# A change to a kernel

A Trainium2 kernel in raw Bass. Each change is traced through the code before it is run; then its result is given, and at the end why.

## The inputs

From the reference program:

~~~python
kernel_name = 'mk_gnn_preln_d2_gnn_r8_89a80f'
~~~

The reference program's inputs, by name, type and shape:

~~~text
x: float32 [6250, 64]
src: int32 [206250]
dst: int32 [206250]
edge_attr_64: float32 [206250, 64]
edge_weight: float32 [206250]
L0_gnn_W1: float32 [128, 64]
L0_gnn_b1: float32 [64]
L0_gnn_W2: float32 [64, 64]
L0_gnn_b2: float32 [64]
L0_gnn_U1: float32 [128, 64]
L0_gnn_c1: float32 [64]
L0_gnn_U2: float32 [64, 64]
L0_gnn_c2: float32 [64]
~~~

## The kernel

This version passes the check below. Parts that the changes do not touch are left out, as marked.

~~~python
from contextlib import ExitStack
import concourse.bass as bass
from concourse import mybir
ALU = mybir.AluOpType
ACT = mybir.ActivationFunctionType
F32 = mybir.dt.float32
I32 = mybir.dt.int32
BF16 = mybir.dt.bfloat16
F16 = mybir.dt.float16
AX_X = mybir.AxisListType.X
ds = bass.ds
P = 128
# ... lines 13 to 18 left out
NP = 125
BLK = 5
CN = NP * BLK
BC = BLK * D
# ... lines 23 to 27 left out
SLACK = 31.0
# ... lines 29 to 38 left out
RAW = 4
# ... lines 40 to 95 left out
def build(nc, x, src, dst, edge_attr, edge_weight, w1, b1, w2, b2, u1, c1, u2, c2, out):
# ... lines 97 to 99 left out
    CHUNKS = NB // BLK
    FULL = E // GE
    GROUPS = FULL + 1
# ... lines 103 to 116 left out
    SUMMED = [min(GROUPS, -int(-(CN * (c + 1) + SLACK) // per_group) + 1) for c in range(CHUNKS)]
    READY = [SUMMED[c] + 6 for c in range(CHUNKS)]
# ... lines 119 to 126 left out
    def updating(s):
        return any(SUMMED[c] <= s < SUMMED[c] + GAP for c in range(CHUNKS))
# ... lines 129 to 167 left out
    assert SUMMED[FINAL] == GROUPS and SUMMED[FINAL - 1] + GAP + 2 <= GROUPS and ready_for(BATCHES - 1)
# ... lines 169 to 192 left out
    with ExitStack() as ctx:
# ... lines 194 to 209 left out
        sq_all = sb("sq", [P, 2 * BC])
# ... lines 211 to 297 left out
        HELD_END = HELD + (EARLY - RAW - IN_H2) * ROWS
        assert RAW * ROWS <= LATE * QUAD * CW + 2 * QCOLS and IN_H2 * ROWS <= NB * D and ROWS <= 2 * BC
        assert HELD_END <= N + W - WB and EARLY > RAW + IN_H2 >= BOTH > RAW and BOTH % RING == 0
        def flat_rows(g):
            if g < RAW:
                return late_all[:, g * ROWS:(g + 1) * ROWS]
            if g < RAW + IN_H2:
                return h2_all[:, (g - RAW) * ROWS:(g - RAW + 1) * ROWS]
            at = N + HELD + (g - RAW - IN_H2) * ROWS
# ... lines 307 to 340 left out
        mid_bank = pair[1][:, 1, :]
        sum_bank = mid_bank[:, 2 * QCOLS:2 * QCOLS + 2 * W]
        build_pair = [pair[2], pair[3]]
        assert max(SPLIT * NP, BC, 2 * QCOLS) <= 2 * QCOLS and 2 * QCOLS + 2 * W <= 512
# ... lines 345 to 356 left out
        def tall(slot):
            return pair[2][0:NP, slot, 0:BC]
# ... lines 359 to 472 left out
        def chunked(t, c):
            return t[:, ds(c * BC, BC)]
# ... lines 475 to 513 left out
        def _(sp):
# ... lines 515 to 554 left out
            def load_late(n, c, q, fresh):
                if n == 0:
                    sp.wait_ge(pre_made, RAW)
# ... lines 558 to 664 left out
        def _(pool):
# ... lines 666 to 697 left out
            def fast_gather(g):
# ... lines 699 to 704 left out
                gather(x if g < RAW else table1, g, rows_of(g))
# ... lines 706 to 714 left out
            for g in range(RAW):
# ... lines 716 to 719 left out
            for g in range(RAW, BOTH):
# ... lines 721 to 738 left out
        def _(act):
# ... lines 740 to 751 left out
            act.dma_start(idx[:, 1:RAW, :], src[0:(RAW - 1) * GE].rearrange("(g p t) -> p g t", p=P, t=T)
# ... lines 753 to 780 left out
            def keep_sources():
                for j in range(4):
                    keep(j, idx, RAW if j < 2 else 0)
# ... lines 784 to 843 left out
            def relu_g(c, half):
# ... lines 845 to 847 left out
                of = final_g[half] if c == FINAL else mid_bank
# ... lines 849 to 865 left out
            def fast_groups():
# ... lines 867 to 871 left out
                for s in range(GROUPS):
                    if s < GROUPS:
# ... lines 874 to 876 left out
                        if s + 1 < RAW:
                            square_raw(s + 1)
                        for j in range(2, T // 2):
                            keep_tiles(s, j)
                            if s + 1 < RAW and j == 2:
                                root_raw(s + 1)
                        if s + 1 < RAW:
# ... lines 884 to 894 left out
                    for c in range(CHUNKS):
                        if s == SUMMED[c]:
                            relu_g(c, 0)
                        if s == SUMMED[c] + 1:
                            relu_g(c, 1)
                        if s == SUMMED[c] + 2:
                            clear_sums(c)
                        if s == SUMMED[c] + 3:
                            square(2)(c, 0)
                        if s == SUMMED[c] + 4:
# ... lines 905 to 951 left out
        def _(pe):
# ... lines 953 to 1068 left out
            def halves_before(g):
                return sum(min(max(g - at, 0), 2) for at in SUMMED)
            def updates_before(g):
                return sum(at + 2 < g for at in SUMMED)
# ... lines 1073 to 1108 left out
            def late_products(s, first, upto):
                joined = late_joined(s, first, upto)
                for i in range(first, upto, 2 if joined else 1):
                    n, c, q = LATE_AT[s][i]
                    if i == first:
                        wait_count(pe, late_kept, n)
                        wait_count(pe, x1_made, sum(SUMMED[k] < s for k in range(CHUNKS)))
# ... lines 1116 to 1125 left out
                    for h in range(BLK - 1):
                        pe.matmul(half_of(mid_bank, h)[:, at:at + many * QCOLS],
                                  h2[:, (c * BLK + h) * D:(c * BLK + h + 1) * D], held[:, :, h, :],
                                  start=(h < 2), stop=False)
                    for k in range(2):
                        to = half_of(mid_bank, k)[:, at:at + many * QCOLS].rearrange("p (s c) -> p s c", s=many)
# ... lines 1132 to 1142 left out
            def make_g(c, half):
                cols = (0, SPLIT * NP) if half == 0 else (SPLIT * NP, CN)
                to = final_g[half] if c == FINAL else mid_bank
# ... lines 1146 to 1148 left out
                elif half == 0:
                    wait_count(pe, late_kept, late_by(SUMMED[c]))
                    pe.wait_ge(acc_added, min(SUMMED[c] + 1, GROUPS))
                    wait_count(pe, x1_made, c)
                else:
                    pe.wait_ge(g_staged, 2 * c + 1)
                    pe.wait_ge(acc_added, min(SUMMED[c] + 2, GROUPS))
# ... lines 1156 to 1160 left out
            def make_up(c):
                pe.wait_ge(g_staged, 2 * c + 2)
                pe.wait_ge(acc_added, min(SUMMED[c] + 3, GROUPS))
                to = final_up if c == FINAL else mid_bank
# ... lines 1165 to 1168 left out
            def fast_groups():
# ... lines 1170 to 1174 left out
                for s in range(GROUPS):
                    if s < GROUPS:
                        for t in range(4):
                            build_tile(s, t)
                        if RAW <= s + 1 < GROUPS:
# ... lines 1180 to 1189 left out
                        if s + 1 < RAW:
# ... lines 1191 to 1203 left out
                    for c in range(CHUNKS):
                        if s == SUMMED[c]:
                            make_g(c, 0)
                        if s == SUMMED[c] + 1:
                            make_g(c, 1)
                        if s == SUMMED[c] + 2:
# ... lines 1210 to 1246 left out
            def turn_sums(c):
                pe.wait_ge(acc2_added, LAST_BATCH[c] + 1)
                wait_count(pe, out_staged, c)
                for b in range(BLK):
                    n0 = c * CN + b * NP
                    last = pe.matmul(mid_bank[0:NP, b * D:(b + 1) * D], acc_wide[:, n0:n0 + NP], twice[:, :],
# ... lines 1253 to 1320 left out
        def _(dve):
# ... lines 1322 to 1506 left out
            def add_fast(g):
                slot = g % TWO
                if g >= RAW:
                    gathered_wait(dve, g, g % RING, 0)
                else:
                    dve.wait_ge(q_made, g + 1)
                of = q_bank.rearrange("p (t f) -> p t f", f=D)
                if g < RAW:
                    dve.tensor_copy(pre[:, slot, :, :], of).then_inc(pre_made, 1)
                else:
                    dve.tensor_tensor(pre[:, slot, :, :], rows_of(g), of, ALU.add).then_inc(pre_made, 1)
            def centre_raw(g):
                of = rows_of(g)
                gathered_wait(dve, g, g % RING, 0)
                dve.tensor_reduce(e_sum[:, :], of, AX_X, ALU.add).then_inc(raw_dve, 1)
                dve.wait_ge(raw_dve, after_raw(RAW_DVE, "summed", g))
                dve.tensor_scalar(e_mean[:, :], e_sum[:, :], 1.0 / D, None, ALU.mult).then_inc(raw_dve, 1)
                dve.wait_ge(raw_dve, after_raw(RAW_DVE, "mean", g))
                dve.tensor_tensor(of, of, spread(e_mean[:, :], D), ALU.subtract).then_inc(raw_dve, 1)
            def variance_raw(g):
                dve.wait_ge(raw_act, after_raw(RAW_ACT, "sq", g))
                dve.tensor_reduce(e_var[:, :], sq_all[:, 0:ROWS].rearrange("p (t f) -> p t f", f=D), AX_X,
                                  ALU.add).then_inc(raw_dve, 1)
            def normalise_raw(g):
                of = rows_of(g)
                dve.wait_ge(raw_act, after_raw(RAW_ACT, "std", g))
                dve.reciprocal(e_rstd[:, :], e_std[:, :]).then_inc(raw_dve, 1)
                dve.wait_ge(raw_dve, after_raw(RAW_DVE, "rstd", g))
                dve.scalar_tensor_tensor(out=of, in0=of, scalar=0.0, in1=spread(e_rstd[:, :], D), op0=ALU.max,
                                         op1=ALU.mult).then_inc(raw_dve, 1)
            def make_hot(g):
                dve.tensor_tensor(hot[:, g % TWO, :, :], iota_bc, over_window(rel[:, g, :]),
                                  ALU.is_equal).then_inc(hot_made, 1)
            def add_sums(g):
                start = dve.value_load(base_row[0:1, g:g + 1], min_val=0, max_val=N)
                to, count = sums1[:, ds(start, W)], nodes[DEG:DEG + 1, ds(start, W)]
                wait_step(dve, group_done, g)
                wait_step(dve, acc_added, g - 1)
                dve.tensor_tensor(to, to, sum_bank[:, 0:W], ALU.add)
                dve.tensor_tensor(count, count, sum_bank[DEG:DEG + 1, W:2 * W], ALU.add).then_inc(acc_added, 1)
            def sum_hot(g):
                wait_step(dve, hot_made, g)
                dve.tensor_reduce(hot_sum[:, g % TWO, :], hot[:, g % TWO, :, :].rearrange("p t w -> p w t"), AX_X,
                                  ALU.add).then_inc(hot_summed, 1)
            def make_quad(q):
                g, t = q // 2, q % 2 * 4
                def keys_of(u):
                    return dve.tensor_scalar(hot_key[q % 2][:, u, :], iota_key[:, :], key[:, g, t + u:t + u + 1], None,
                                             ALU.is_equal)
                dve.tensor_tensor(hot_eq[q % 2], iota_lo[:, :, :], over(lo[:, g, t:t + 4], P),
                                  ALU.is_equal).then_inc(eq_made, 1)
                wait_count(dve, pair_built, 2 * (q - 1))
                for k in range(PARTS):
                    keys_of(k)
                    if k == 0:
                        dve.wait_ge(eq_made, q + 1)
                    dve.tensor_tensor(hot_w[q % 2][k], hot_eq[q % 2], over(part[k][:, g, t:t + 4], P), ALU.mult)
                keys_of(PARTS).then_inc(quad_made, 1)
            def add_up(c, up):
                wait_step(dve, up_made, c)
                dve.tensor_tensor(chunked(x_all, c), chunked(x_all, c), up, ALU.add).then_inc(x1_made, 1)
                wait_step(dve, x1_made, c)
            def stage_h2(c, slot):
                normalise(2, c, chunked(row_all, c), h2_staged)
            def keep_late(s, first, upto):
                for i in range(first, upto):
                    n, c, q = LATE_AT[s][i]
                    if i == first:
                        dve.wait_ge(late_done, n + upto - first)
                    at = late_place(s, i) * QCOLS
                    to, of = late_sum[n % BACK], mid_bank[:, at:at + QCOLS]
                    if LATE_FRONT[n] is not None or ready_for(2 * q):
                        dve.wait_ge(late_back[n % BACK], 16 * back_loads(n))
                        dve.tensor_tensor(to, of, to, ALU.add).then_inc(late_kept, 1)
                    else:
                        if n >= BACK:
                            dve.wait_ge(late_stored[n % BACK], 16 * (n // BACK))
                        dve.tensor_copy(to, of).then_inc(late_kept, 1)
            def fast_groups():
                centre_raw(0)
                make_quad(0)
                variance_raw(0)
# ... lines 1589 to 1598 stand in the diff
                    if s == EARLY + 8:
                        dve.wait_ge(sums_cleared, 8)
                    if s < GROUPS:
                        sum_hot(s)
                    many = len(LATE_AT.get(s - 1, []))
                    keep_late(s - 1, 1 if many == 3 else 0, many)
                    for q in (2 * s + 2, 2 * s + 3):
                        if q < 2 * GROUPS:
                            make_quad(q)
                        if q % 2 == 0 and s + 1 < RAW:
                            variance_raw(s + 1)
# ... lines 1610 to 1615 stand in the diff
                            centre(2)(c, 0)
                        if s == SUMMED[c] + 4:
                            variance(2)(c, 0)
                        if s == SUMMED[c] + 5:
                            stage_h2(c, 0)
                add_sums(GROUPS - 1)
                add_up(FINAL, final_up[0:NP, 0:BC])
                centre(2)(FINAL, 0)
                variance(2)(FINAL, 0)
                stage_h2(FINAL, 0)
                many = len(LATE_AT[GROUPS - 1])
                keep_late(GROUPS - 1, 1 if many == 3 else 0, many)
            def keep_u(q):
                many = groups_of(q)
                dve.wait_ge(piece_used, FIRST_PIECE[q + 1])
                dve.wait_ge(s_loaded[q % SLOTS], 16 * (q // SLOTS + 1))
                if q == 0:
                    dve.wait_ge(pads_cleared, 1)
                wait_count(dve, u_turned, q - 1)
                dve.tensor_tensor(u_side[:, q % 2, 0:many * D].rearrange("p (g c) -> p g c", g=many)[:, :, 0:GC],
                                  end_bank[q % 2][:, 0:many * GC].rearrange("p (g c) -> p g c", g=many),
                                  s_back[:, q % SLOTS, 0:many * GC].rearrange("p (g c) -> p g c", g=many),
                                  ALU.add).then_inc(u_kept, 1)
            def place(b):
                wide_by = 2 * WB if b == 0 else WB
                if b == 0:
                    dve.wait_ge(off_shifted, 1)
                wait_count(dve, f_made, b - 3)
                dve.tensor_scalar(place_hot[:, b % 4, 0:wide_by], iota[:, 0:wide_by], node_off[:, b:b + 1], None,
                                  ALU.is_equal).then_inc(place_made, 1)
            def put(b):
                dve.wait_ge(f_made, b + 1)
                wait_count(dve, acc2_added, b)
                if b == 0:
                    last = acc_wide[:, N + W - WB:N + W]
                    dve.tensor_tensor(last, last, add_bank[0][:, 0:WB], ALU.add)
                first, at = (0, WB) if b == 0 else (window(b), 0)
                to, of = acc_wide[:, first:first + WB], add_bank[b % 2][:, at:at + WB]
                dve.tensor_tensor(to, to, of, ALU.add).then_inc(acc2_added, 1)
            def fast_end():
                dve.wait_ge(pair_built, TILES // 2)
                dve.memset(bld[:, 768:768 + 4 * P], 0.0).then_inc(pads_cleared, 1)
                dve.wait_ge(cols_kept, 1)
                dve.tensor_scalar(node_off[D:P, 0:1], node_off[D:P, 0:1], float(SHIFT), None,
                                  ALU.add).then_inc(off_shifted, 1)
                dve.wait_ge(acc2_cleared, CHUNKS)
                for i in range(ENDS + 3):
                    if i < ENDS:
                        keep_u(i)
                    for b in batches_of(i - 2):
                        put(b)
                    for b in batches_of(i):
                        place(b)
                    for c in range(CHUNKS):
                        if i == LAST_BATCH[c] // 2 + 3:
                            dve.wait_ge(a_turned, c + 1)
                            dve.tensor_tensor(chunked(x_all, c), chunked(x_all, c), mid_bank[0:NP, 0:BC],
                                              ALU.add).then_inc(out_staged, 1)
            def windows(acc, m, g, done, weigh):
                n0 = (g + done) * WINDOWS
                dve.tensor_copy(key_now[:, :], at_group(rel, g)).then_inc(key_moved, 1)
                moved0 = (g + done) * (WINDOWS + 1)
                with dve.Fori(0, WINDOWS) as k:
                    dve.wait_ge(key_moved, moved0 + k + 1)
                    dve.tensor_tensor(hot[:, 0, :, :], iota_bc, over_window(key_now[:, :]),
                                      ALU.is_equal).then_inc(whot_made, 1)
                    dve.wait_ge(whot_made, n0 + k + 1)
                    if weigh:
                        dve.tensor_tensor(hot[:, 0, :, :], hot[:, 0, :, :], over_window(at_group(wgt_by_row, g)),
                                          ALU.mult).then_inc(whot_weighed, 1)
                    dve.tensor_scalar(key_now[:, :], key_now[:, :], -float(W), None,
                                      ALU.add).then_inc(key_moved, 1)
                    dve.wait_ge(wseg_made, n0 + k + 1)
                    to = acc[:, ds(k * W, W)]
                    dve.tensor_tensor(to, to, pair[3][0:m, 0, 0:W], ALU.add).then_inc(wacc_added, 1)
                    dve.wait_ge(wacc_added, n0 + k + 1)
            def slow1(g, place):
                add_product(g, place, pair[place % TWO][:, 1, :])
                windows(acc1, D + 1, g, 0, False)
                dve.wait_ge(group_done, g + 1)
            def slow2(g, slot):
                windows(acc2, D, g, GROUPS, True)
                dve.wait_ge(group_done, g + 1 + GROUPS)
            def slow_up(c, slot):
                add_up(c, tall(slot))
# ... lines 1701 to 1736 left out
~~~

## The check

Each version is built for the chip and then run in the instruction-level simulator with its race detector on. The run must end, and the outputs must be finite and agree with the reference within bounds. A version can fail by a data race, a semaphore race, a deadlock, NaN or inf, wrong values, a read of memory that it has not written, or a refusal by the build. The simulator fills memory that was never written with NaN and refuses most reads of bytes that still belong to an earlier tile. The race detector takes semaphore waits and drains, with what follows from them, as order. Queue order serves between TensorE's matmuls and transposes, except in the row-tile case below; on another engine it does not order a compute instruction's write after an earlier compute instruction's read, whatever the distance. It also counts as data races, when nothing orders them, two engines on one PSUM bank and 32-partition quadrant, reads included; two matmuls from different row tiles of one tiling mode into one bank and quadrant; and two Pool instructions in which different Q7 cores both read or both write the same 16 partitions, the cores being counted from each operand's start partition. A wait on an engine's compute instruction covers its earlier compute instructions. Most reads of SBUF or PSUM bytes last written under another tensor's name are refused, padding included.

## Change 1, to the kernel above

~~~diff
--- before.py
+++ after.py
@@ -1589,10 +1589,11 @@
                 normalise_raw(0)
                 make_quad(1)
                 for s in range(GROUPS):
-                    if 1 <= s <= GROUPS:
+                    if 1 <= s < RAW:
                         add_sums(s - 1)
+                    if s < RAW:
+                        add_fast(s)
                     if s < GROUPS:
-                        add_fast(s)
                         make_hot(s)
                     if s + 1 < RAW:
                         centre_raw(s + 1)
@@ -1610,6 +1611,9 @@
                             normalise_raw(s + 1)
                         if q % 2 == 0 and len(LATE_AT.get(s, [])) == 3:
                             keep_late(s, 0, 1)
+                        if q % 2 == 0 and RAW <= s + 1 < GROUPS:
+                            add_sums(s)
+                            add_fast(s + 1)
                     for c in range(CHUNKS):
                         if s == SUMMED[c] + 3:
                             add_up(c, mid_bank[0:NP, 0:BC])
~~~

### Trace

1. Diff, in order.
Hunk 1: the top-of-trip `add_sums(s - 1)` now runs only for `1 <= s < RAW` (s = 1..3), and the top-of-trip `add_fast(s)` only for s = 0..3. `make_hot(s)` stays.
Hunk 2: in the `q` loop, at `q = 2s+2`, after `keep_late(s, 0, 1)`, it adds `add_sums(s)` and `add_fast(s + 1)` when `RAW <= s + 1 < GROUPS`, so for s = 3..GROUPS-2.
Touched: `sum_bank` (part of `mid_bank`), `base_row`, `sums1`, `nodes`, `rows_of(g)`, `pre`, `q_bank`; semaphores `group_done`, `acc_added`, `gathered`, `pre_made`. No new buffer or shape.

2. Is each call made exactly once, in order?
`add_sums`: 0, 1, 2 at the top of s = 1, 2, 3; then 3 in trip 3, 4 in trip 4, up to GROUPS-2 in trip GROUPS-2; GROUPS-1 by the line after the loop.
`add_fast`: 0..3 at the top, then 4 in trip 3, up to GROUPS-1 in trip GROUPS-2.
`wait_step(dve, acc_added, g - 1)` still sees ascending g. The counts agree; nothing is lost or doubled.

3. Do the operands stay legal? The moved instructions are unchanged VectorE operations with one PSUM input each (`sum_bank`, or `of` of `q_bank`), which the Trainium skill's PSUM page allows. That closes.

4. New Vector order in a trip s >= 4: `make_hot(s)`, `sum_hot(s)`, `keep_late(s-1)`, `make_quad(2s+2)`, `keep_late(s,0,1)`, `add_sums(s)`, `add_fast(s+1)`, `make_quad(2s+3)`, then the `CHUNKS` block with `add_up`, `centre`, `variance`, `stage_h2`.
Before, `add_sums(s)` stood at the top of trip s+1, after both `make_quad(2s+3)` and `add_up` of trip s. Each is a candidate for something `group_done` needs.

5. Does group s need quad 2s+3? `make_quad` sets `g, t = q // 2, q % 2 * 4`, so group s uses quads 2s and 2s+1. Quad 2s+1 is made in trip s-1 (or before the loop for s = 0). Quad 2s+3 belongs to group s+1. `make_quad(2s+2)` waits `pair_built` at 2(2s+1) = 4s+2, which is the two pairs of each quad up to 2s. No cycle here.

6. Does group s need `add_up` of trip s? `add_sums(s)` begins with `wait_step(dve, group_done, g)`, the sums of group s, which land in `sum_bank = mid_bank[:, 2 * QCOLS:...]`.
The Tensor side has, in trip at+2 with at = `SUMMED[c]`, its branch `if s == SUMMED[c] + 2`; its body is left out, but `make_up(c)` waits `acc_added` at `SUMMED[c] + 3` and writes `to = final_up if c == FINAL else mid_bank`. For c < FINAL the update therefore sits in `mid_bank`.
Vector takes it out in trip at+3: `if s == SUMMED[c] + 3: add_up(c, mid_bank[0:NP, 0:BC])`, which ends in `.then_inc(x1_made, 1)`.

7. May Tensor write group at+3's sums before that read? Both are in one bank, and partitions 0..124 touch all four quadrants. The Trainium skill's PSUM page says that a TensorE write and a VectorE read of one bank and quadrant at once is `PSUM_COLLISION`. So a wait must stand between.
The printed helper gives it: `updates_before(g)` returns `sum(at + 2 < g for at in SUMMED)`. For g = at+3 it already counts chunk c; for g = at+2 it does not. With `halves_before(g)` it has the form of a count of mid-bank users to be drained before group g.
The call sites are left out. No printed Vector signal can stand in: `hot_made`, `pre_made` and the quads of group at+3 are all given before `add_up(c)`.

8. Could the sums of group at+3 be issued a trip later on Tensor? `make_g(c, 0)`, in trip `SUMMED[c]`, waits `acc_added` at `SUMMED[c] + 1`, so group s's sums precede the end of Tensor trip s. No lag is available to save it.

9. Trace trip s = at+3 for a chunk c < FINAL.
Vector reaches `add_sums(at+3)` at q = 2s+2 and waits for `group_done` of group at+3. Tensor, before those sums, waits for `x1_made` to reach c+1. That increment comes from `add_up(c)`, which Vector issues only after the q loop of this same trip. Each waits on the other for ever.
Before the change Vector ran `add_up(c)` at the end of trip at+3 and `add_sums(at+3)` at the top of at+4, which is free of the cycle.

10. Does that trip occur with the new condition? The assertion `SUMMED[FINAL - 1] + GAP + 2 <= GROUPS` puts a non-final chunk inside the loop; at+3 < GROUPS-1 if GAP is at least 3, which the update's span (at to at+2) suggests.
`s + 1 >= RAW` holds, since at+4 >= 4 for any at >= 0. The first non-final chunk meets it.

11. Remaining places: `add_fast(s+1)` writes `pre` slot `(s+1) % 2` earlier, but after `group_done` of s; its `q_bank` producer lines are left out. It comes behind the blocked wait anyway.

12. Weighing: counts and operands hold. The moved `add_sums(s)` stands ahead of `add_up` in trips `SUMMED[c] + 3`, while the sums it waits for must follow that `add_up` through `mid_bank`. The cycle holds on every schedule. The forecast is a deadlock; the one unseen link is the call site of `updates_before`.

Verdict before the run: it deadlocks (chance of passing: 6 in 100).

### Result

The version deadlocked.

~~~text
DeadlockException: Deadlock detected!
simulate(): machine quiescent with 48 timeline(s) still parked — deadlock:
  core 0 I-18899: parked on SemWait { wait: SyncWait { sync_type: semaphore, id: 158, ant_name: Some("ln_cent"), wait_mode: sem_ge_imm, wait_value: Some(11), wait_reg: None }, receive_overhead_ns: 8 }
  core 0 I-23785: parked on SemWait { wait: SyncWait { sync_type: semaphore, id: 215, ant_name: Some("x1_made"), wait_mode: sem_ge_imm, wait_value: Some(1), wait_reg: None }, receive_overhead_ns: 29 }
[cut]
~~~

## Trying a fix

Step 9 found it: `x1_made` at 1 is the wait for chunk 0, which only the later `add_up(0, ...)` meets. `ln_cent` at 11 likely belongs to the square behind `centre(2)(0, 0)`. Both calls must precede `add_sums(s)` in trip `SUMMED[c] + 3`.

~~~diff
--- before.py
+++ after.py
@@ -1612,11 +1612,13 @@
                         if q % 2 == 0 and len(LATE_AT.get(s, [])) == 3:
                             keep_late(s, 0, 1)
+                        if q % 2 == 0:
+                            for c in range(CHUNKS):
+                                if s == SUMMED[c] + 3:
+                                    add_up(c, mid_bank[0:NP, 0:BC])
+                                    centre(2)(c, 0)
                         if q % 2 == 0 and RAW <= s + 1 < GROUPS:
                             add_sums(s)
                             add_fast(s + 1)
                     for c in range(CHUNKS):
-                        if s == SUMMED[c] + 3:
-                            add_up(c, mid_bank[0:NP, 0:BC])
-                            centre(2)(c, 0)
                         if s == SUMMED[c] + 4:
                             variance(2)(c, 0)
~~~

The update now leaves `mid_bank` and raises `x1_made` before Vector waits for that trip's sums, and `centre` keeps its old place ahead of them. Each call still runs once per chunk, so the counts stay. The risk is an unseen producer of `q_bank` or of `up_made` that needs `make_quad(2s+3)`, or a hidden dependence on `variance` or `stage_h2`, which now follow `add_sums(s)`. The earlier trips make that unlikely. Chance of passing: 80 in 100.

The patched version passed the check.

The run confirms that the early `add_sums` and `add_fast` pass the check once `add_up` and `centre` precede them; the patched version was not run on a chip. The patch cures the fault. That both calls must precede is not shown: the `x1_made` wait gives a reason for `add_up` alone. The owner of the `ln_cent` wait is a guess at left-out lines.

## Why change 1 failed

The rule comes from the code: Vector runs its queue in order, so a wait placed ahead of the increment it depends on never ends.

Before the change, `add_sums(s)` stood at the top of the next trip, behind `add_up`, so the update had left `mid_bank` before Vector waited for the next sums there.

A chip would hang as well: the cycle lies in semaphore waits on in-order queues, and the Trainium skill's page on hangs lists unsatisfiable waits as a usual cause.

The trace in hindsight. The forecast was right, and step 9 decided it.

Step 6 is loose: `add_sums` begins with `dve.value_load`, and its wait for `group_done` comes after that. Several steps rested on unseen lines or inference, among them step 7 on the call site of `updates_before`, step 10 on GAP being at least 3, and step 8 on extending the printed `acc_added` waits, which cover trips at to at+2, to trip at+3. Step 12 is therefore false where it calls the call site of `updates_before` the one unseen link.

The failing run settles that some instruction waits for the first `add_up` and never gets it. It does not say which wait on `x1_made` that is: `late_products` also has one. The patched version keeps the early `add_sums` and `add_fast` and passes, which bears out the order that step 9 names.

To carry over. When a wait is moved earlier on an in-order engine queue, list every increment it now overtakes on that queue, and check whether the work that must satisfy the wait needs one of them first, directly or through a chain of waits on other engines. A shared PSUM bank is one place where such a need arises.
